# A change to a kernel

A Trainium2 kernel in raw Bass. Each change is traced through the code before it is run; then its result is given, and at the end why.

## The inputs

From the reference program:

~~~python
kernel_name = 'mk_conv_attn_hybrid_d4_conv_nchw256_r4_8990c9'
~~~

The reference program's inputs, by name, type and shape:

~~~text
x: float32 [32, 64, 16, 16]
L0_conv_dw0_w: float32 [64, 1, 3, 3]
L0_conv_dw0_s: float32 [64]
L0_conv_dw0_b: float32 [64]
L0_conv_f0_w1: float32 [128, 64, 1, 1]
L0_conv_f0_s1: float32 [128]
L0_conv_f0_b1: float32 [128]
L0_conv_f0_w2: float32 [64, 128, 1, 1]
L0_conv_f0_s2: float32 [64]
L0_conv_f0_b2: float32 [64]
L0_conv_wq: float32 [64, 64]
L0_conv_wkv: float32 [128, 64]
L0_conv_pos: float32 [1, 49, 64]
L0_conv_scale_p: float32 [1, 1, 64]
L0_conv_dwc_w: float32 [16, 1, 5, 5]
L0_conv_dwc_b: float32 [16]
L0_conv_proj_w: float32 [64, 64]
L0_conv_proj_b: float32 [64]
L0_conv_dw1_w: float32 [64, 1, 3, 3]
L0_conv_dw1_s: float32 [64]
L0_conv_dw1_b: float32 [64]
L0_conv_f1_w1: float32 [128, 64, 1, 1]
L0_conv_f1_s1: float32 [128]
L0_conv_f1_b1: float32 [128]
L0_conv_f1_w2: float32 [64, 128, 1, 1]
L0_conv_f1_s2: float32 [64]
L0_conv_f1_b2: float32 [64]
L1_conv_fc1_w: float32 [16, 64]
L1_conv_ln_g: float32 [16]
L1_conv_ln_b: float32 [16]
L1_conv_fc2_w: float32 [64, 16]
L1_conv_x_weight: float32 [1]
L2_attn_W_x: float32 [128, 64]
L2_attn_b_x: float32 [128]
L2_attn_W_slice: float32 [16, 16]
L2_attn_b_slice: float32 [16]
L2_attn_W_temp: float32 [1, 16]
L2_attn_b_temp: float32 [1]
L2_attn_W_out: float32 [64, 128]
L2_attn_b_out: float32 [64]
L2_ffn_U_i: float32 [64, 64]
L2_ffn_V_i: float32 [64, 64]
L2_ffn_b_i: float32 [64]
L2_ffn_U_f: float32 [64, 64]
L2_ffn_V_f: float32 [64, 64]
L2_ffn_b_f: float32 [64]
L2_ffn_U_c: float32 [64, 64]
L2_ffn_V_c: float32 [64, 64]
L2_ffn_b_c: float32 [64]
L2_ffn_U_o: float32 [64, 64]
L2_ffn_V_o: float32 [64, 64]
L2_ffn_b_o: float32 [64]
L3_attn_q_weight: float32 [64, 64]
L3_ffn_gate_w: float32 [64, 16]
L3_ffn_gate_b: float32 [16]
L3_ffn_w1: float32 [16, 64, 128]
L3_ffn_w2: float32 [16, 64, 128]
L3_ffn_w3: float32 [16, 128, 64]
~~~

## The kernel

This version passes the check below. Parts that the changes do not touch are left out, as marked.

~~~python
from contextlib import ExitStack
import numpy as np
import concourse.bass as bass
from concourse import mybir
ALU = mybir.AluOpType
ACT = mybir.ActivationFunctionType
AXX = mybir.AxisListType.X
F32 = mybir.dt.float32
F16 = mybir.dt.float16
BF16 = mybir.dt.bfloat16
P = 128
C = 64
B = 32
HB = B // 2
SIDE = 16
HW = SIDE * SIDE
COLS = HB * HW
TW = 512
TILES = COLS // TW
PADW = SIDE + 1
PADI = PADW * PADW
# ... lines 22 to 26 left out
E = 16
HID = 128
SEG = [(0, 7), (7, 7), (14, 2)]
XSCALE = 2.0 ** 10
LAYOUT = {
# ... lines 32 to 35 left out
    "rest": dict(dw1_w=9, dw1_s=1, dw1_b=1, f1_w1=256, f1_s1=1, f1_b1=1, f1_w2=256, f1_s2=1, f1_b2=1,
                 center=128, mean=128, pair=128, fold=128, group16=128, fc1=32, ln_g=32, ln_b=32, fc2=128,
# ... lines 38 to 43 left out
class StageSemaphores:
    def __init__(self, nc, prefix):
        self.nc, self.prefix, self.made = nc, prefix, []
    def __call__(self, name):
        self.made.append(self.nc.alloc_semaphore(f"{self.prefix}_{name}"))
        return self.made[-1]
    def __enter__(self):
        return self
    def __exit__(self, *_):
        self.nc.clear_and_free_semaphores(self.made)
        self.nc.all_engine_barrier()
class Mem:
    pass
def tile_of(ap, t):
    return ap[:, bass.ds(t * TW, TW)]
# ... lines 59 to 62 left out
def conv_ffn_stage(nc, m, layer, out, stats=None):
# ... lines 64 to 67 left out
    with ExitStack() as c:
        def sb(name, shape, dt=F32):
            return c.enter_context(nc.sbuf_tensor(f"L{layer}_{name}", shape, dt))
        sem = c.enter_context(StageSemaphores(nc, f"L{layer}"))
# ... lines 72 to 82 left out
        down_done, branch_ready, out_ready, stat_ready = (sem("down_done"), sem("branch_ready"),
                                                          sem("out_ready"), sem("stat_ready"))
        block = c.enter_context(nc.Block())
        if layer == 0:
            @block.sync
            def _(sp):
                xd = m.x.rearrange("(h g b) c n -> g h c b n", h=2, b=4)
                for g in range(4):
                    if g == 0:
                        sp.dma_start(m.chunk["conv0"][:], m.dram["conv0"]).then_inc(m.conv0_landed, 16)
                    for h in range(2):
                        sp.dma_start(xin[C * h:C * h + C, g * 1024:(g + 1) * 1024].rearrange(
                            "p (b n) -> p b n", b=4), xd[g, h]).then_inc(x_landed[g], 16)
                for name, s in (("attn", m.attn_landed), ("rest", m.rest_landed)):
                    sp.dma_start(m.chunk[name][:], m.dram[name]).then_inc(s, 16)
                sp.dma_start(m.w12[:], m.dram["w12"]).then_inc(m.moe_landed, 16)
                sp.dma_start(m.w3[:], m.dram["w3"]).then_inc(m.moe_landed, 16)
        @block.gpsimd
        def _(pool):
            if layer == 0:
                pool.memset(m.xpad[:], 0.0).then_inc(pad_zeroed, 1)
                pool.wait_ge(pad_zeroed, 1)
                for g in range(4):
                    pool.wait_ge(x_landed[g], 32)
                    for a in range(2):
                        pool.tensor_copy(padded(m.xpad, 2 * g + a, 0, 0),
                                         xin[:, (2 * g + a) * TW:(2 * g + a + 1) * TW].rearrange(
                                             "p (a r c) -> p a r c", a=2, r=SIDE)).then_inc(pad_ready, 1)
        @block.tensor
        def _(pe):
# ... lines 113 to 139 left out
        def _(act):
# ... lines 141 to 165 left out
        def _(dve):
# ... lines 167 to 176 left out
                dve.tensor_scalar(diag[:, q, :], p["ident"], taps[:, q:q + 1], None, ALU.mult)\
# ... lines 178 to 199 left out
def attention_stage(nc, m, x2):
# ... lines 201 to 205 left out
    with ExitStack() as c:
        def sb(name, shape, dt=F32):
            return c.enter_context(nc.sbuf_tensor(f"att_{name}", shape, dt))
        sem = c.enter_context(StageSemaphores(nc, "att"))
# ... lines 210 to 212 left out
        bias = sb("bias", [P, 1])
# ... lines 214 to 231 left out
        block = c.enter_context(nc.Block())
        bank = m.bank
# ... lines 234 to 237 left out
        def _(pool):
            pool.sem_inc(s["out_ready"], 1)
# ... lines 240 to 261 left out
        def _(pe):
# ... lines 263 to 340 left out
        def _(act):
# ... lines 342 to 366 left out
            def turned(i, n):
                act.wait_ge(s["qt_done"], U * i + n + 2)
                act.wait_ge(s["y_done"], U * i + n + 1)
                act.activation(qt[:, n % 2, :], bank[5][:, 0:P], ACT.Copy).then_inc(s["qt_ready"], 1)
# ... lines 371 to 381 left out
            with act.Fori(0, TILES // 2) as i:
# ... lines 383 to 402 left out
                for j, (u0, nu) in enumerate(chunks):
                    act.wait_ge(s["proj_done"], 5 * i + j + 1)
                    act.activation(proj[:, u0 * P:(u0 + nu) * P], bank[proj_bank[j]][:, 0:nu * P], ACT.Identity,
                                   bias=bias[:, 0:1]).then_inc(s["proj_ready"], 1)
        @block.vector
        def _(dve):
# ... lines 409 to 413 left out
            dve.tensor_tensor(inv_sc[:], sc[:, 2, :], sc[:, 3, :], ALU.add).then_inc(s["inv_ready"], 1)
# ... lines 415 to 420 left out
            dve.tensor_scalar(floor[:], inv_sc[:], 1e-6, None, ALU.mult).then_inc(s["inv_ready"], 1)
# ... lines 422 to 431 left out
                dve.tensor_tensor(b[:, 0], kps, over3(pos[:]), ALU.add).then_inc(s["inv_ready"], 1)
# ... lines 433 to 505 left out
def weight_scale_stage(nc, m):
    p = m.par
    with ExitStack() as c:
        sem = c.enter_context(StageSemaphores(nc, "ws"))
        top = c.enter_context(nc.sbuf_tensor("ws_top", [P, 4], F32))
        ones = c.enter_context(nc.sbuf_tensor("ws_ones", [1, P], F32))
        step, turned, spread = sem("step"), sem("turned"), sem("spread")
        block = c.enter_context(nc.Block())
        @block.tensor
        def _(pe):
            pe.wait_ge(step, 3)
            pe.transpose(m.bank[0][0:1, 0:P], top[:, 1:2], p["ident"]).then_inc(turned, 1)
            pe.wait_ge(step, 5)
            pe.matmul(m.bank[1][:, 0:1], ones[:], top[0:1, 3:4], start=True, stop=True).then_inc(spread, 1)
        @block.vector
        def _(dve):
# ... lines 522 to 540 left out
def whiten_stage(nc, m):
    p = m.par
    with ExitStack() as c:
        def sb(name, shape, dt=F32):
            return c.enter_context(nc.sbuf_tensor(f"wh_{name}", shape, dt))
        sem = c.enter_context(StageSemaphores(nc, "wh"))
# ... lines 547 to 564 left out
        ga, bias = sb("ga", [P, HB]), sb("bias", [P, HB])
# ... lines 566 to 572 left out
        block = c.enter_context(nc.Block())
        bank = m.bank
        @block.tensor
        def _(pe):
# ... lines 577 to 631 left out
        def _(act):
# ... lines 633 to 653 left out
        def _(dve):
# ... lines 655 to 661 left out
            dve.sem_inc(s["out_ready"], 4)
            for n in range(HB):
                ins = dve.bn_aggr(mv[:, n, :], m.stats[:, n, :])
# ... lines 665 to 684 left out
            dve.tensor_reduce(sums[:, 1:2], xv[:], AXX, ALU.add).then_inc(s["sums_ready"], 1)
# ... lines 686 to 731 left out
            link(dve.scalar_tensor_tensor(sigma[:], p["ident"], 1.0 / (B * HW), sigma[:], ALU.mult, ALU.add))
            link(dve.tensor_tensor(pw[:, 3, :], sigma[:], p["ident"], ALU.mult))
            dve.tensor_reduce(sums[:, 2:3], pw[:, 3, :], AXX, ALU.add).then_inc(s["trace_in"], 1)
# ... lines 735 to 738 left out
            dve.scalar_tensor_tensor(pw[:, 0, :], p["ident"], -0.5, pw[:, 3, :], ALU.mult, ALU.add)\
# ... lines 740 to 750 left out
            link(dve.tensor_tensor(bias[:], gate[:], b[:], ALU.mult))
            dve.wait_ge(s["wb_done"], 1)
            link(dve.tensor_tensor(bias[:], bias[:], bank[0][:, 0:HB], ALU.add))
            dve.sem_inc(s["b_ready"], 1)
            def matrix(n, k):
                dve.tensor_scalar(mat[:, k, :], wP[:], a[:, bass.ds(n, 1)], None, ALU.mult).then_inc(s["scaled"], 1)
                dve.wait_ge(s["scaled"], n + 1)
                dve.scalar_tensor_tensor(mat[:, k, :], p["ident"], ga[:, bass.ds(n, 1)], mat[:, k, :],
                                         ALU.mult, ALU.add).then_inc(s["mat_ready"], 1)
            dve.wait_ge(s["wp_ready"], 1)
            with dve.Fori(0, HB // 4) as i:
                for k in range(4):
                    dve.wait_ge(s["app_done"], 4 * i + 1)
                    matrix(4 * i + k, k)
                for k in range(4):
                    n = 4 * i + k
                    dve.wait_ge(s["app_done"], n + 2)
# ... lines 768 to 773 stand in the diff
    with ExitStack() as c:
# ... lines 775 to 781 stand in the diff
        ex = sb("ex", [P, 2, 2, TW])
        tot, f = sb("tot", [P, 2, 4]), sb("f", [P, 4, 4])
# ... lines 784 to 977 stand in the diff
    CH = STEPS * HB
    SC = 2.0 ** 12
    with ExitStack() as c:
        def sb(name, shape, dt=F32):
# ... lines 982 to 987 stand in the diff
        vs, rest = sb("vs", [P, 3, P]), sb("rest", [P, 3, P])
        vp = [sb(f"v{k}", [P, 3, P], BF16) for k in range(3)]
        gates, ig, cell, hc, tc = (sb("gates", [P, 3, HB]), sb("ig", [P, HB]), sb("cell", [P, HB]),
                                   sb("hc", [P, HB]), sb("tc", [P, HB]))
        og = sb("og", [P, HB])
        h1, h2 = sb("h1", [P, HB], F16), sb("h2", [P, HB], F16)
        names = ("split_step w_step u_ready centred sq_ready var_done std_ready inv_ready xn_ready zeros warm z_done "
                 "gates_ready ig_ready cell_ready tc_ready og_ready h1_ready h32_ready h2_ready hc_ready "
                 "out_ready").split()
        sem = c.enter_context(StageSemaphores(nc, "ls"))
        s = {n: sem(n) for n in names}
        block = c.enter_context(nc.Block())
        bank = m.bank
        xn_bt = xn[:, 0:COLS].rearrange("p (t b) -> p b t", b=HB)
        hs_bt = hs[:].rearrange("p (t b) -> p b t", b=HB)
        xa_bt = m.xa[:].rearrange("p (b t) -> p b t", b=HB)
        @block.tensor
        def _(pe):
            pe.sem_inc(s["var_done"], 1)
            with pe.Fori(0, TILES // 4) as i:
                for k in range(4):
                    pe.wait_ge(s["xn_ready"], 4 * i + 1)
                    pe.matmul(bank[k][:], p["center"], tile_of(m.xa, 4 * i + k), start=True, stop=True)\
                      .then_inc(s["centred"], 1)
                for k in range(4):
                    pe.wait_ge(s["sq_ready"], 4 * i + k + 1)
                    pe.matmul(bank[4 + k][:], p["mean"], sq[:, k, :], start=True, stop=True)\
                      .then_inc(s["var_done"], 1)
            def prepare(chunk, b, part):
                if part == 0:
                    pe.matmul(bank[b][:, 0:3 * CH], bias[0:3, :], p["gate_sel"][0:3, :], start=True, stop=False,
# ... lines 1019 to 1023 left out
            pe.wait_ge(s["xn_ready"], TILES + 1)
# ... lines 1025 to 1048 left out
        def _(act):
            act.activation(std[:, 0, 0:1], p["ident"][:, 0:1], ACT.Sqrt).then_inc(s["warm"], 1)
            act.wait_ge(s["warm"], 1)
            with act.Fori(0, TILES // 4) as i:
                for k in range(4):
                    act.wait_ge(s["centred"], 4 * i + k + 1)
                    act.wait_ge(s["var_done"], 4 * i + 1)
                    act.activation(sq[:, k, :], bank[k][:], ACT.Square).then_inc(s["sq_ready"], 1)
                for k in range(4):
                    act.wait_ge(s["var_done"], 4 * i + k + 2)
                    act.wait_ge(s["xn_ready"], 4 * i + 1)
                    act.activation(std[:, k, :], bank[4 + k][:], ACT.Sqrt, bias=m.eps5[:, 0:1])\
                       .then_inc(s["std_ready"], 1)
            act.wait_ge(s["xn_ready"], TILES + 1)
            act.activation(std[:, 0, 0:1], p["ident"][:, 0:1], ACT.Tanh).then_inc(s["warm"], 1)
            with act.Fori(0, HW // (2 * STEPS)) as i:
                for b in range(2):
                    for q in range(STEPS):
                        t = 2 * STEPS * i + STEPS * b + q
                        act.wait_ge(s["z_done"], t + 1)
                        act.activation(gates[:], bank[b][:, 3 * q * HB:3 * (q + 1) * HB].rearrange(
                            "p (g b) -> p g b", g=3), ACT.Tanh).then_inc(s["gates_ready"], 1)
                        act.wait_ge(s["cell_ready"], t + 1)
# ... lines 1072 to 1079 stand in the diff
            pool.wait_ge(s["split_step"], 2)
            pool.tensor_tensor(m.wp[1][:], scaled, m.wp[0][:], ALU.subtract).then_inc(s["split_step"], 1)
        @block.vector
        def _(dve):
            dve.sem_inc(s["xn_ready"], 1)
            count = [0]
            def link(ins):
                count[0] += 1
                ins.then_inc(s["w_step"], 1)
# ... lines 1089 to 1093 left out
            link(dve.tensor_scalar(bias[0:3, :], p["lstm_b"][0:3, :], p["lstm_half"][0:3, :], None, ALU.mult))
# ... lines 1095 to 1099 left out
            dve.memset(xn[:, COLS:COLS + CH], 0.0)
# ... lines 1101 to 1108 left out
            with dve.Fori(0, TILES // 4) as i:
                for k in range(4):
                    t = 4 * i + k
                    dve.wait_ge(s["std_ready"], t + 1)
                    dve.reciprocal(std[:, k, :], std[:, k, :]).then_inc(s["inv_ready"], 1)
                    dve.wait_ge(s["inv_ready"], t + 1)
                    dve.tensor_tensor(xn_bt[:, bass.ds(2 * t, 2), :], bank[k][:].rearrange("p (b t) -> p b t", b=2),
                                      std[:, k, :].rearrange("p (b t) -> p b t", b=2), ALU.mult)\
                       .then_inc(s["xn_ready"], 1)
            with dve.Fori(0, HW // (2 * STEPS)) as i:
                for b in range(2):
# ... lines 1120 to 1141 left out
                    dve.scalar_tensor_tensor(x, hs_bt[:, :, bass.ds(t0, STEPS)], 1.0 / SC, x, ALU.mult, ALU.add)\
                       .then_inc(s["out_ready"], 1)
def sigmoid_attention_stage(nc, m):
    p = m.par
    with ExitStack() as c:
        def sb(name, shape, dt=F32):
            return c.enter_context(nc.sbuf_tensor(f"sg_{name}", shape, dt))
        sem = c.enter_context(StageSemaphores(nc, "sg"))
        sq, std, xn = sb("sq", [P, 2, TW]), sb("std", [P, 2, TW]), sb("xn", [P, 2, TW])
# ... lines 1151 to 1155 left out
        s = {n: sem(n) for n in names}
        block = c.enter_context(nc.Block())
        bank = m.bank
        SB = (6, 7, 3)
        @block.tensor
        def _(pe):
# ... lines 1162 to 1167 left out
                    pe.matmul(bank[k][:], p["center"], tile_of(m.xa, 2 * i + k), start=True, stop=True)\
# ... lines 1169 to 1208 left out
        def _(act):
# ... lines 1210 to 1234 left out
        def _(dve):
            dve.sem_inc(s["xt_ready"], 1)
            dve.sem_inc(s["out_ready"], 1)
            dve.memset(qz[:], 0.0).then_inc(s["zeroed"], 1)
            with dve.Fori(0, TILES // 2) as i:
                for k in range(2):
                    t = 2 * i + k
                    dve.wait_ge(s["std_ready"], t + 1)
                    dve.reciprocal(std[:, k, :], std[:, k, :]).then_inc(s["inv_ready"], 1)
                    dve.wait_ge(s["inv_ready"], t + 1)
                    dve.tensor_tensor(xn[:, k, :], bank[k][:], std[:, k, :], ALU.mult).then_inc(s["xn_ready"], 1)
                for k in range(2):
                    t = 2 * i + k
                    dve.wait_ge(s["xt_done"], t + 1)
                    dve.wait_ge(s["v_done"], 4 * t + 1)
                    dve.tensor_copy(xt[:], bank[5][:]).then_inc(s["xt_ready"], 1)
                    dve.wait_ge(s["v_done"], 4 * t + 5)
                    x = tile_of(m.xa, t)
                    dve.tensor_tensor(x, bank[k][:], x, ALU.add).then_inc(s["out_ready"], 1)
def route_stage(nc, m):
    p = m.par
    G = TILES * 4 * 2
    with ExitStack() as c:
        def sb(name, shape, dt=F32):
            return c.enter_context(nc.sbuf_tensor(f"ro_{name}", shape, dt))
        sem = c.enter_context(StageSemaphores(nc, "ro"))
        sq, std, xn = sb("sq", [P, 2, TW]), sb("std", [P, 2, TW]), sb("xn", [P, 2, TW])
# ... lines 1262 to 1270 left out
        block = c.enter_context(nc.Block())
        bank = m.bank
        @block.tensor
        def _(pe):
# ... lines 1275 to 1278 left out
                    pe.matmul(bank[k][:], p["center"], tile_of(m.xa, 2 * i + k), start=True, stop=True)\
# ... lines 1280 to 1301 left out
        def _(act):
            act.activation(std[:, 0, 0:1], p["ident"][:, 0:1], ACT.Sqrt).then_inc(s["warm"], 1)
            act.wait_ge(s["warm"], 1)
            with act.Fori(0, TILES // 2) as i:
                for k in range(2):
                    act.wait_ge(s["centred"], 2 * i + k + 1)
                    act.activation(sq[:, k, :], bank[k][:], ACT.Square).then_inc(s["sq_ready"], 1)
                for k in range(2):
                    act.wait_ge(s["var_done"], 2 * i + k + 1)
                    act.activation(std[:, k, :], bank[2 + k][:], ACT.Sqrt, bias=m.eps5[:, 0:1])\
                       .then_inc(s["std_ready"], 1)
            act.wait_ge(s["exp_in"], 1)
            act.activation(e[:], lg[:], ACT.Exp).then_inc(s["e_ready"], 1)
            for t in range(TILES):
                act.wait_ge(s["dt_done"], t + 1)
                act.activation(dt[:, t, :], bank[6 + t % 2][0:2 * E, :], ACT.Copy).then_inc(s["dt_ready"], 1)
        @block.sync
        def _(sp):
            for t in range(TILES):
                sp.wait_ge(s["dt_ready"], t + 1)
                sp.dma_start(m.route[:, :, t, :].rearrange("h e n -> (h e) n"), dt[:, t, :])\
                  .then_inc(s["stored"], 16)
            sp.wait_ge(s["stored"], 16 * TILES)
        @block.vector
        def _(dve):
            dve.sem_inc(s["lg_ready"], 1)
            dve.sem_inc(s["xn_ready"], 1)
# ... lines 1329 to 1335 left out
                    dve.tensor_tensor(xn[:, k, :], bank[k][:], std[:, k, :], ALU.mult).then_inc(s["xn_ready"], 1)
# ... lines 1337 to 1380 left out
def expert_stage(nc, m):
    p = m.par
    with ExitStack() as c:
        def sb(name, shape, dt=F32):
            return c.enter_context(nc.sbuf_tensor(f"ex_{name}", shape, dt))
        sem = c.enter_context(StageSemaphores(nc, "ex"))
# ... lines 1387 to 1389 left out
        s = {n: sem(n) for n in ("warm", "up1_done", "up2_done", "gated_ready", "hid_ready", "down_done",
                                 "part_ready", "acc_ready")}
        d_landed = [sem(f"d_landed{k}") for k in range(2)]
        stored = [sem(f"stored{k}") for k in range(2)]
        block = c.enter_context(nc.Block())
        bank = m.bank
        N = 2 * E
        @block.sync
        def _(sp):
# ... lines 1399 to 1422 left out
        def _(pool):
            pool.sem_inc(s["acc_ready"], 2)
            with pool.Fori(0, TILES // 2) as i:
                for k in range(2):
                    t = 2 * i + k
                    pool.wait_ge(stored[k], 32 * i + 1)
                    for e in range(E):
                        pool.wait_ge(s["part_ready"], E * t + e + 3)
                        if e:
                            pool.wait_ge(s["acc_ready"], E * t + e + 2)
                        pool.tensor_tensor(acc[:, k, :], part[:, e % 2, :],
                                           acc[:, k, :] if e else tile_of(m.xa, t), ALU.add)\
                            .then_inc(s["acc_ready"], 1)
        @block.tensor
        def _(pe):
# ... lines 1438 to 1447 left out
            def down(t, n):
                e, h = n // 2, n % 2
                pe.wait_ge(s["hid_ready"], N * t + n + 3)
                if h == 0:
                    pe.wait_ge(s["part_ready"], E * t + e + 1)
# ... lines 1453 to 1462 left out
        def _(act):
            act.sem_inc(s["gated_ready"], 2)
            act.activation(gated[:, 0, 0:1], p["ident"][:, 0:1], ACT.Silu).then_inc(s["warm"], 1)
            act.wait_ge(s["warm"], 1)
            with act.Fori(0, TILES // 2) as i:
                for k in range(2):
                    for n in range(N):
                        r = N * (2 * i + k) + n
                        act.wait_ge(s["up1_done"], r + 1)
                        act.wait_ge(s["hid_ready"], r + 1)
                        act.activation(gated[:, n % 2, :], bank[n % 2][:], ACT.Silu, scale=m.unscale[:, 0:1])\
                           .then_inc(s["gated_ready"], 1)
        @block.vector
        def _(dve):
            dve.sem_inc(s["hid_ready"], 2)
            dve.sem_inc(s["part_ready"], 2)
            with dve.Fori(0, TILES // 2) as i:
                for k in range(2):
# ... lines 1481 to 1488 left out
                    def gather(e):
                        dve.wait_ge(s["down_done"], N * t + 2 * e + 3)
                        dve.wait_ge(s["acc_ready"], E * t + e + 1)
# ... lines 1492 to 1510 left out
def build(nc, x, dram, out):
    m = Mem()
    m.x, m.dram, m.out = x, dram, out
    with ExitStack() as c:
        m.chunk = {n: c.enter_context(nc.sbuf_tensor(f"par_{n}", [P, widths(n)], F32)) for n in LAYOUT}
        m.w12 = c.enter_context(nc.sbuf_tensor("w12", [P, 2 * E * HID], F32))
        m.w3 = c.enter_context(nc.sbuf_tensor("w3", [P, E * C], F32))
        m.xpad = c.enter_context(nc.sbuf_tensor("xpad", [P, (HB + 1) * PADI + 2 * PADW + 2], F32))
        m.xa = c.enter_context(nc.sbuf_tensor("xa", [P, COLS], F32))
        m.bank = [c.enter_context(nc.psum_tensor(f"bank{k}", [P, TW], F32)) for k in range(8)]
# ... lines 1521 to 1524 left out
        m.par = param_views(m)
        m.eps5 = m.par["eps5"]
        conv_ffn_stage(nc, m, 0, m.xa)
        attention_stage(nc, m, m.xa)
        m.stats = c.enter_context(nc.sbuf_tensor("stats", [P, HB, 6], F32))
        m.wrange = c.enter_context(nc.sbuf_tensor("wrange", [P, 2], F32))
        m.wscale = c.enter_context(nc.sbuf_tensor("wscale", [P, 1], F32))
        m.unscale = c.enter_context(nc.sbuf_tensor("unscale", [P, 1], F32))
# ... lines 1533 to 1538 stand in the diff
        sigmoid_attention_stage(nc, m)
        m.route = nc.dram_tensor("route", (2, E, TILES, TW), F32, kind="Internal").ap()
        m.xs = [c.enter_context(nc.sbuf_tensor(f"xs{h}", [P, COLS], F16)) for h in range(2)]
        route_stage(nc, m)
        expert_stage(nc, m)
def both(w, cols=None):
# ... lines 1545 to 1550 left out
def rows(v):
    return np.ascontiguousarray(np.broadcast_to(v[None, :], (P, v.size)))
# ... lines 1553 to 1566 left out
def lay_out(v):
# ... lines 1568 to 1621 left out
    q["b_x_row"] = rows(np.tile(v["L2_attn_b_x"], 2))
    q["w_slice"] = heads8(v["L2_attn_W_slice"].T)
    q["b_slice"] = np.tile(v["L2_attn_b_slice"], 8)[:, None]
# ... lines 1625 to 1668 left out
~~~

## The check

Each version is built for the chip and then run in the instruction-level simulator with its race detector on. The run must end, and the outputs must be finite and agree with the reference within bounds. A version can fail by a data race, a semaphore race, a deadlock, NaN or inf, wrong values, a read of memory that it has not written, or a refusal by the build. The simulator fills memory that was never written with NaN and refuses most reads of bytes that still belong to an earlier tile. The race detector takes semaphore waits and drains, with what follows from them, as order. Queue order serves between TensorE's matmuls and transposes, except in the row-tile case below; on another engine it does not order a compute instruction's write after an earlier compute instruction's read, whatever the distance. It also counts as data races, when nothing orders them, two engines on one PSUM bank and 32-partition quadrant, reads included; two matmuls from different row tiles of one tiling mode into one bank and quadrant; and two Pool instructions in which different Q7 cores both read or both write the same 16 partitions, the cores being counted from each operand's start partition. A wait on an engine's compute instruction covers its earlier compute instructions. Most reads of SBUF or PSUM bytes last written under another tensor's name are refused, padding included.

## Change 1, to the kernel above

~~~diff
--- before.py
+++ after.py
@@ -768,6 +768,51 @@
                     x = m.xa[:, bass.ds(n * HW, HW)]
                     dve.scalar_tensor_tensor(x, bank[k + 1][:, 0:HW], bias[:, bass.ds(n, 1)], x, ALU.add, ALU.add)\
                        .then_inc(s["out_ready"], 1)
+def layer_norm_stage(nc, m, prefix, out_tile):
+    p = m.par
+    with ExitStack() as c:
+        sem = c.enter_context(StageSemaphores(nc, prefix))
+        sq = c.enter_context(nc.sbuf_tensor(f"{prefix}_sq", [P, 4, TW], F32))
+        std = c.enter_context(nc.sbuf_tensor(f"{prefix}_std", [P, 4, TW], F32))
+        s = {n: sem(n) for n in ("warm", "centred", "sq_ready", "var_done", "std_ready", "inv_ready", "xn_ready")}
+        block = c.enter_context(nc.Block())
+        bank = m.bank
+        @block.tensor
+        def _(pe):
+            with pe.Fori(0, TILES // 4) as i:
+                for k in range(4):
+                    pe.wait_ge(s["xn_ready"], 4 * i + k + 1)
+                    pe.matmul(bank[k][:], p["center"], tile_of(m.xa, 4 * i + k), start=True, stop=True)\
+                      .then_inc(s["centred"], 1)
+                for k in range(4):
+                    pe.wait_ge(s["sq_ready"], 4 * i + k + 1)
+                    pe.matmul(bank[4 + k][:], p["mean"], sq[:, k, :], start=True, stop=True)\
+                      .then_inc(s["var_done"], 1)
+        @block.scalar
+        def _(act):
+            act.activation(std[:, 0, 0:1], p["ident"][:, 0:1], ACT.Sqrt).then_inc(s["warm"], 1)
+            act.wait_ge(s["warm"], 1)
+            with act.Fori(0, TILES // 4) as i:
+                for k in range(4):
+                    act.wait_ge(s["centred"], 4 * i + k + 1)
+                    act.activation(sq[:, k, :], bank[k][:], ACT.Square).then_inc(s["sq_ready"], 1)
+                for k in range(4):
+                    act.wait_ge(s["var_done"], 4 * i + k + 1)
+                    act.wait_ge(s["xn_ready"], 4 * i + k + 1)
+                    act.activation(std[:, k, :], bank[4 + k][:], ACT.Sqrt, bias=m.eps5[:, 0:1])\
+                       .then_inc(s["std_ready"], 1)
+        @block.vector
+        def _(dve):
+            dve.sem_inc(s["xn_ready"], 4)
+            with dve.Fori(0, TILES // 4) as i:
+                for k in range(4):
+                    t = 4 * i + k
+                    dve.wait_ge(s["std_ready"], t + 1)
+                    dve.reciprocal(std[:, k, :], std[:, k, :]).then_inc(s["inv_ready"], 1)
+                    dve.wait_ge(s["inv_ready"], t + 1)
+                    dve.tensor_tensor(out_tile(t), bank[k][:].rearrange("p (b t) -> p b t", b=2),
+                                      std[:, k, :].rearrange("p (b t) -> p b t", b=2), ALU.mult)\
+                       .then_inc(s["xn_ready"], 1)
 def slice_attention_stage(nc, m):
     p = m.par
     LOG_NEG_LOG_EPS = float(np.log(-np.log(np.float32(1e-6)), dtype=np.float32))
@@ -775,7 +820,7 @@
         def sb(name, shape, dt=F32):
             return c.enter_context(nc.sbuf_tensor(f"sl_{name}", shape, dt))
         b_slice = sb("b_slice", [P, 1])
-        sq, std, xn = sb("sq", [P, 2, TW]), sb("std", [P, 2, TW]), sb("xn", [P, 2, TW])
+        x = sb("x", [P, 2, TW])
         xps = sb("xps", [P, 2, TW])
         clip, logit = sb("clip", [P, 2, TW]), sb("logit", [P, 2, TW])
         negmax = sb("negmax", [P, 2, 2])
@@ -784,194 +829,236 @@
         xpt = sb("xpt", [P, 2, 4, 2 * P])
         et = sb("et", [P, 2, TW])
         gtm, bm = sb("gtm", [P, 4, P]), sb("bm", [P, 4, P])
-        names = ("bs_ready centred sq_ready var_done std_ready inv_ready xn_ready xp_done xps_ready lt_done "
-                 "clip1 clip2 clip3 logit_ready max_ready negmax_ready ex_ready xpt_done xpt_ready et_done "
-                 "et_ready gt_done gtm_ready b_done f_step bm_ready o_done out_ready warm").split()
+        names = ("x_ready bs_ready xp_done xps_ready lt_done clip1 clip2 inv_temp logit_ready max_ready negmax_ready "
+                 "ex_ready xpt_done xpt_ready et_done et_ready gt_done gtm_ready b_done f_step bm_ready o_done "
+                 "out_ready").split()
         sem = c.enter_context(StageSemaphores(nc, "sl"))
         s = {n: sem(n) for n in names}
         block = c.enter_context(nc.Block())
         bank = m.bank
-        XP, LG, TM = (4, 7), (2, 0), (3, 1)
+        XP, XT, TM, LG, ET, GT, OB = bank[0], bank[1], bank[2], bank[3:5], bank[5], bank[6], bank[7]
+        def run(engine, step):
+            step(-1, 1, True, False)
+            with engine.Fori(0, TILES // 2 - 1) as i:
+                for k in range(2):
+                    step(2 * i + k, k, True, True)
+            step(TILES - 2, 0, True, True)
+            step(TILES - 1, 1, False, True)
         @block.tensor
         def _(pe):
-            pe.sem_inc(s["xpt_done"], 1)
-            pe.sem_inc(s["gt_done"], 1)
-            pe.sem_inc(s["o_done"], 1)
-            pe.sem_inc(s["lt_done"], 1)
-            with pe.Fori(0, TILES // 2) as i:
-                pe.wait_ge(s["out_ready"], 2 * i + 1)
-                pe.wait_ge(s["logit_ready"], 4 * i + 1)
-                for k in range(2):
-                    pe.matmul(bank[k][:], p["center"], tile_of(m.xa, 2 * i + k), start=True, stop=True)\
-                      .then_inc(s["centred"], 1)
-                for k in range(2):
-                    pe.wait_ge(s["sq_ready"], 2 * i + k + 1)
-                    pe.matmul(bank[2 + k][:], p["mean"], sq[:, k, :], start=True, stop=True)\
-                      .then_inc(s["var_done"], 1)
-                for k in range(2):
-                    t = 2 * i + k
-                    pe.wait_ge(s["xn_ready"], 2 * i + 2)
-                    for h in range(2):
-                        pe.wait_ge(s["xps_ready"], 2 * t + 1)
-                        pe.wait_ge(s["gtm_ready"], 2 * i + 1)
-                        pe.wait_ge(s["bm_ready"], 2 * i + 1)
-                        pe.matmul(bank[XP[h]][:], p["w_x"][:, h * P:(h + 1) * P], xn[:, k, :],
-                                  start=True, stop=True).then_inc(s["xp_done"], 1)
-                    pe.wait_ge(s["xpt_ready"], 2 * t + 1)
-                    pe.wait_ge(s["et_ready"], 4 * i + 1)
+            def step(t, k, first, second):
+                u = t + 1
+                def x_of(q, n=1):
+                    return x[:, 1 - k, q * P:(q + n) * P]
+                def project(h):
+                    pe.wait_ge(s["x_ready"], u + 1)
+                    pe.wait_ge(s["xps_ready"], 2 * u + h + 1)
+                    pe.matmul(XP[:], p["w_x"][:, h * P:(h + 1) * P], x_of(0, 4), start=True, stop=True)\
+                      .then_inc(s["xp_done"], 1)
+                def project_by_token(j):
+                    pe.wait_ge(s["xpt_ready"], 2 * u + j + 1)
+                    for q in range(2):
+                        mm = pe.matmul(XT[:, q * 2 * P:(q + 1) * 2 * P], x_of(2 * j + q), p["w_x"],
+                                       start=True, stop=True)
+                    mm.then_inc(s["xpt_done"], 1)
+                def logits(h):
+                    pe.wait_ge(s["xps_ready"], 2 * u + h + 2)
+                    pe.wait_ge(s["clip1"], 2 * u + h + 1)
+                    pe.wait_ge(s["logit_ready"], 2 * u + h + 1)
+                    pe.matmul(TM[:], p["w_temp"], xps[:, h, :], start=True, stop=True)
+                    pe.matmul(LG[h][:], p["w_slice"], xps[:, h, :], start=True, stop=True)\
+                      .then_inc(s["lt_done"], 1)
+                def turn(h):
+                    pe.wait_ge(s["ex_ready"], 4 * t + 2 * h + 2 + 4)
+                    pe.wait_ge(s["et_ready"], 2 * t + h + 1)
                     for q in range(4):
-                        mm = pe.matmul(bank[5 + q // 2][:, (q % 2) * 2 * P:(q % 2 + 1) * 2 * P],
-                                       xn[:, k, q * P:(q + 1) * P], p["w_x"], start=True, stop=True)
-                        if q % 2:
-                            mm.then_inc(s["xpt_done"], 1)
-                    for h in range(2):
-                        pe.wait_ge(s["xps_ready"], 2 * t + h + 2)
-                        pe.wait_ge(s["logit_ready"], 2 * t + 1)
-                        pe.matmul(bank[TM[h]][:], p["w_temp"], xps[:, h, :], start=True, stop=True)
-                        pe.matmul(bank[LG[h]][:], p["w_slice"], xps[:, h, :], start=True, stop=True)\
-                          .then_inc(s["lt_done"], 1)
-                for k in range(2):
-                    t = 2 * i + k
-                    pe.wait_ge(s["xpt_ready"], 4 * i + 5)
-                    pe.wait_ge(s["et_ready"], 2 * t + 1)
-                    for h in range(2):
-                        pe.wait_ge(s["ex_ready"], 4 * t + 2 * h + 3)
-                        for q in range(4):
-                            mm = pe.transpose(bank[5 + h][:, q * P:(q + 1) * P], ex[:, k, h, q * P:(q + 1) * P],
-                                              p["ident"])
-                        mm.then_inc(s["et_done"], 1)
+                        mm = pe.transpose(ET[:, q * P:(q + 1) * P], ex[:, k, h, q * P:(q + 1) * P], p["ident"])
+                    mm.then_inc(s["et_done"], 1)
+                if first:
+                    project(0)
+                    project_by_token(0)
+                    project(1)
+                if second:
+                    turn(0)
+                if first:
+                    logits(0)
+                if second:
+                    turn(1)
+                if first:
+                    project_by_token(1)
+                if second:
                     pe.wait_ge(s["gtm_ready"], t + 1)
+                    pe.wait_ge(s["xpt_ready"], 2 * t + 3)
                     for h in range(2):
                         pe.wait_ge(s["et_ready"], 2 * t + h + 2)
                         for b in range(2):
                             for q in (2 * b, 2 * b + 1):
-                                mm = pe.matmul(bank[4][:, (2 * h + b) * P:(2 * h + b + 1) * P],
+                                mm = pe.matmul(GT[:, (2 * h + b) * P:(2 * h + b + 1) * P],
                                                xpt[:, k, q, h * P:(h + 1) * P], et[:, h, q * P:(q + 1) * P],
                                                start=(q == 2 * b), stop=(q == 2 * b + 1))
                     mm.then_inc(s["gt_done"], 1)
+                if first:
+                    logits(1)
+                if second:
                     pe.wait_ge(s["gtm_ready"], t + 2)
-                    pe.wait_ge(s["bm_ready"], t + 1)
+                    pe.wait_ge(s["out_ready"], t + 1)
                     for n in range(4):
-                        mm = pe.matmul(bank[7][:, n * P:(n + 1) * P], gtm[:, n, :],
+                        mm = pe.matmul(OB[:, n * P:(n + 1) * P], gtm[:, n, :],
                                        p["w_out"][:, (n // 2) * P:(n // 2 + 1) * P], start=True, stop=True)
                     mm.then_inc(s["b_done"], 1)
                     pe.wait_ge(s["bm_ready"], t + 2)
-                    pe.wait_ge(s["out_ready"], t + 1)
-                    pe.wait_ge(s["logit_ready"], 4 * i + 5)
                     for b in range(2):
                         for h in range(2):
-                            mm = pe.matmul(bank[2][:, b * HW:(b + 1) * HW], bm[:, 2 * h + b, :],
+                            mm = pe.matmul(OB[:, b * HW:(b + 1) * HW], bm[:, 2 * h + b, :],
                                            ex[:, k, h, b * HW:(b + 1) * HW], start=(h == 0), stop=(h == 1))
                     mm.then_inc(s["o_done"], 1)
+            run(pe, step)
         @block.scalar
         def _(act):
-            act.sem_inc(s["ex_ready"], 1)
+            act.sem_inc(s["xps_ready"], 1)
             act.sem_inc(s["et_ready"], 1)
-            act.sem_inc(s["xps_ready"], 1)
-            act.activation(std[:, 0, 0:1], p["ident"][:, 0:1], ACT.Sqrt).then_inc(s["warm"], 1)
-            act.wait_ge(s["warm"], 1)
-            with act.Fori(0, TILES // 2) as i:
-                for k in range(2):
-                    act.wait_ge(s["centred"], 2 * i + k + 1)
-                    act.activation(sq[:, k, :], bank[k][:], ACT.Square).then_inc(s["sq_ready"], 1)
-                for k in range(2):
-                    act.wait_ge(s["var_done"], 2 * i + k + 1)
-                    act.activation(std[:, k, :], bank[2 + k][:], ACT.Sqrt, bias=m.eps5[:, 0:1])\
-                       .then_inc(s["std_ready"], 1)
-                for k in range(2):
-                    t = 2 * i + k
+            act.sem_inc(s["ex_ready"], 4)
+            def step(t, k, first, second):
+                u = t + 1
+                def turned(h):
+                    act.wait_ge(s["et_done"], 2 * t + h + 1)
+                    act.wait_ge(s["gt_done"], t + 2)
+                    act.activation(et[:, h, :], ET[:], ACT.Copy).then_inc(s["et_ready"], 1)
+                def exponentials(h):
+                    act.wait_ge(s["negmax_ready"], 2 * u + h + 1)
+                    act.wait_ge(s["o_done"], u + 1)
+                    for b in range(2):
+                        act.activation(ex[:, 1 - k, h, b * HW:(b + 1) * HW], logit[:, h, b * HW:(b + 1) * HW],
+                                       ACT.Exp, bias=negmax[:, h, b:b + 1],
+                                       accum_out=tot[:, 1 - k, 2 * h + b:2 * h + b + 1]).then_inc(s["ex_ready"], 1)
+                if first:
                     for h in range(2):
-                        act.wait_ge(s["xp_done"], 2 * t + h + 1)
-                        act.wait_ge(s["lt_done"], 2 * t + 1)
-                        act.activation(xps[:, h, :], bank[XP[h]][:], ACT.Identity, bias=p["b_x"][:, 0:1])\
+                        act.wait_ge(s["xp_done"], 2 * u + h + 1)
+                        act.wait_ge(s["lt_done"], 2 * u + h + 1)
+                        act.activation(xps[:, h, :], XP[:], ACT.Identity, bias=p["b_x"][:, 0:1])\
                            .then_inc(s["xps_ready"], 1)
-                    for h in range(2):
-                        act.wait_ge(s["negmax_ready"], 2 * t + h + 1)
-                        act.wait_ge(s["o_done"], 2 * i + 1)
-                        for b in range(2):
-                            act.activation(ex[:, k, h, b * HW:(b + 1) * HW], logit[:, h, b * HW:(b + 1) * HW],
-                                           ACT.Exp, bias=negmax[:, h, b:b + 1],
-                                           accum_out=tot[:, k, 2 * h + b:2 * h + b + 1]).then_inc(s["ex_ready"], 1)
-                for k in range(2):
-                    t = 2 * i + k
-                    for h in range(2):
-                        act.wait_ge(s["et_done"], 2 * t + h + 1)
-                        act.wait_ge(s["gt_done"], t + 1)
-                        act.activation(et[:, h, :], bank[5 + h][:], ACT.Copy).then_inc(s["et_ready"], 1)
+                if second:
+                    turned(0)
+                    turned(1)
+                if first:
+                    exponentials(0)
+                    exponentials(1)
+            run(act, step)
         @block.vector
         def _(dve):
-            dve.sem_inc(s["xpt_ready"], 1)
-            dve.sem_inc(s["bm_ready"], 1)
-            dve.sem_inc(s["gtm_ready"], 1)
-            dve.sem_inc(s["logit_ready"], 1)
-            dve.sem_inc(s["out_ready"], 1)
+            for n, start in (("clip1", 1), ("logit_ready", 2), ("xpt_ready", 1), ("gtm_ready", 1), ("out_ready", 1),
+                             ("bm_ready", 1)):
+                dve.sem_inc(s[n], start)
             dve.tensor_scalar(b_slice[:], p["b_slice"], LOG_NEG_LOG_EPS, None, ALU.subtract).then_inc(s["bs_ready"], 1)
             dve.wait_ge(s["bs_ready"], 1)
-            with dve.Fori(0, TILES // 2) as i:
-                for k in range(2):
-                    t = 2 * i + k
-                    dve.wait_ge(s["std_ready"], t + 1)
-                    dve.reciprocal(std[:, k, :], std[:, k, :]).then_inc(s["inv_ready"], 1)
-                    dve.wait_ge(s["inv_ready"], t + 1)
-                    dve.wait_ge(s["xpt_done"], 4 * i + 1)
-                    dve.tensor_tensor(xn[:, k, :], bank[k][:], std[:, k, :], ALU.mult).then_inc(s["xn_ready"], 1)
-                for k in range(2):
-                    t = 2 * i + k
-                    for j in range(2):
-                        dve.wait_ge(s["xpt_done"], 2 * t + j + 2)
-                        if k == 0:
-                            dve.wait_ge(s["gt_done"], 2 * i + 1)
-                        dve.tensor_tensor(xpt[:, k, 2 * j:2 * j + 2, :],
-                                          bank[5 + j][:].rearrange("p (q n) -> p q n", q=2),
-                                          p["b_x_row"].unsqueeze(1).broadcast_to([P, 2, 2 * P]), ALU.add)\
-                           .then_inc(s["xpt_ready"], 1)
-                    for h in range(2):
-                        n = 2 * t + h
-                        dve.wait_ge(s["lt_done"], n + 2)
-                        dve.tensor_scalar(clip[:, h, :], bank[TM[h]][:], p["b_temp"][:, 0:1], 0.4, ALU.add, ALU.min)\
-                           .then_inc(s["clip1"], 1)
-                        dve.wait_ge(s["clip1"], n + 1)
-                        dve.tensor_scalar(clip[:, h, :], clip[:, h, :], -0.4, 0.5, ALU.max, ALU.add)\
-                           .then_inc(s["clip2"], 1)
-                        dve.wait_ge(s["clip2"], n + 1)
-                        dve.reciprocal(clip[:, h, :], clip[:, h, :]).then_inc(s["clip3"], 1)
-                        dve.wait_ge(s["clip3"], n + 1)
-                        dve.wait_ge(s["ex_ready"], 4 * t + 1)
-                        dve.scalar_tensor_tensor(logit[:, h, :], bank[LG[h]][:], b_slice[:, 0:1], clip[:, h, :],
-                                                 ALU.add, ALU.mult).then_inc(s["logit_ready"], 1)
-                        dve.wait_ge(s["logit_ready"], n + 2)
-                        dve.tensor_reduce(negmax[:, h, :], logit[:, h, :].rearrange("p (b n) -> p b n", b=2),
-                                          AXX, ALU.max).then_inc(s["max_ready"], 1)
-                        dve.wait_ge(s["max_ready"], n + 1)
-                        dve.tensor_scalar(negmax[:, h, :], negmax[:, h, :], -1.0, None, ALU.mult)\
-                           .then_inc(s["negmax_ready"], 1)
-                for k in range(2):
-                    t = 2 * i + k
-                    dve.wait_ge(s["ex_ready"], 4 * t + 5)
-                    dve.reciprocal(f[:, 0, :], tot[:, k, :]).then_inc(s["f_step"], 1)
-                    dve.wait_ge(s["f_step"], 5 * t + 1)
-                    dve.tensor_tensor(f[:, 1, :], tot[:, k, :], f[:, 0, :], ALU.mult).then_inc(s["f_step"], 1)
-                    dve.wait_ge(s["f_step"], 5 * t + 2)
-                    dve.tensor_scalar(f[:, 1, :], f[:, 1, :], 1e-5, None, ALU.add).then_inc(s["f_step"], 1)
-                    dve.wait_ge(s["f_step"], 5 * t + 3)
-                    dve.reciprocal(f[:, 2, :], f[:, 1, :]).then_inc(s["f_step"], 1)
-                    dve.wait_ge(s["f_step"], 5 * t + 4)
-                    dve.tensor_tensor(f[:, 2, :], f[:, 2, :], f[:, 0, :], ALU.mult).then_inc(s["f_step"], 1)
-                    dve.wait_ge(s["f_step"], 5 * t + 5)
-                    dve.tensor_tensor(f[:, 3, :], f[:, 2, :], f[:, 0, :], ALU.mult)
-                    dve.wait_ge(s["gt_done"], t + 2)
-                    dve.tensor_tensor(gtm[:], bank[4][:].rearrange("p (n g) -> p n g", n=4),
+            def step(t, k, first, second):
+                u = t + 1
+                def tokens(j):
+                    dve.wait_ge(s["xpt_done"], 2 * u + j + 1 + 3)
+                    dve.wait_ge(s["gt_done"], u + 1)
+                    dve.tensor_tensor(xpt[:, 1 - k, 2 * j:2 * j + 2, :], XT[:].rearrange("p (q n) -> p q n", q=2),
+                                      p["b_x_row"].unsqueeze(1).broadcast_to([P, 2, 2 * P]), ALU.add)\
+                       .then_inc(s["xpt_ready"], 1)
+                def clips(h):
+                    n = 2 * u + h
+                    dve.wait_ge(s["lt_done"], n + 3)
+                    dve.tensor_scalar(clip[:, h, :], TM[:], p["b_temp"][:, 0:1], 0.4, ALU.add, ALU.min)\
+                       .then_inc(s["clip1"], 1)
+                    if second and h == 0:
+                        normaliser(0)
+                    dve.wait_ge(s["clip1"], n + 2)
+                    dve.tensor_scalar(clip[:, h, :], clip[:, h, :], -0.4, 0.5, ALU.max, ALU.add)\
+                       .then_inc(s["clip2"], 1)
+                    if second and h == 0:
+                        normaliser(1)
+                    dve.wait_ge(s["clip2"], n + 1)
+                    dve.reciprocal(clip[:, h, :], clip[:, h, :]).then_inc(s["inv_temp"], 1)
+                def scaled(h):
+                    n = 2 * u + h
+                    dve.wait_ge(s["inv_temp"], n + 1)
+                    dve.wait_ge(s["ex_ready"], 4 * u + 2 * h + 2)
+                    dve.scalar_tensor_tensor(logit[:, h, :], LG[h][:], b_slice[:, 0:1], clip[:, h, :],
+                                             ALU.add, ALU.mult).then_inc(s["logit_ready"], 1)
+                def largest(h):
+                    n = 2 * u + h
+                    dve.wait_ge(s["logit_ready"], n + 3)
+                    dve.tensor_reduce(negmax[:, h, :], logit[:, h, :].rearrange("p (b n) -> p b n", b=2),
+                                      AXX, ALU.max).then_inc(s["max_ready"], 1)
+                    dve.wait_ge(s["max_ready"], n + 1)
+                    dve.tensor_scalar(negmax[:, h, :], negmax[:, h, :], -1.0, None, ALU.mult)\
+                       .then_inc(s["negmax_ready"], 1)
+                def normaliser(j):
+                    if j:
+                        dve.wait_ge(s["f_step"], 6 * t + j)
+                    else:
+                        dve.wait_ge(s["ex_ready"], 4 * t + 8)
+                    if j == 0:
+                        ins = dve.reciprocal(f[:, 0, :], tot[:, k, :])
+                    elif j == 1:
+                        ins = dve.tensor_tensor(f[:, 1, :], tot[:, k, :], f[:, 0, :], ALU.mult)
+                    elif j == 2:
+                        ins = dve.tensor_scalar(f[:, 1, :], f[:, 1, :], 1e-5, None, ALU.add)
+                    elif j == 3:
+                        ins = dve.reciprocal(f[:, 2, :], f[:, 1, :])
+                    elif j == 4:
+                        ins = dve.tensor_tensor(f[:, 2, :], f[:, 2, :], f[:, 0, :], ALU.mult)
+                    else:
+                        ins = dve.tensor_tensor(f[:, 3, :], f[:, 2, :], f[:, 0, :], ALU.mult)
+                    ins.then_inc(s["f_step"], 1)
+                if first:
+                    tokens(0)
+                    clips(0)
+                elif second:
+                    normaliser(0)
+                    normaliser(1)
+                if second:
+                    normaliser(2)
+                if first:
+                    scaled(0)
+                if second:
+                    normaliser(3)
+                if first:
+                    tokens(1)
+                if second:
+                    normaliser(4)
+                if first:
+                    largest(0)
+                if second:
+                    normaliser(5)
+                    dve.wait_ge(s["gt_done"], t + 3)
+                    dve.wait_ge(s["bm_ready"], t + 1)
+                    dve.tensor_tensor(gtm[:], GT[:].rearrange("p (n g) -> p n g", n=4),
                                       p["headmask"].unsqueeze(1).broadcast_to([P, 4, P]), ALU.mult)\
                        .then_inc(s["gtm_ready"], 1)
+                if first:
+                    clips(1)
+                if second:
                     dve.wait_ge(s["b_done"], t + 1)
-                    dve.wait_ge(s["gtm_ready"], t + 2)
-                    dve.tensor_tensor(bm[:], bank[7][:].rearrange("p (n g) -> p n g", n=4),
+                    dve.wait_ge(s["f_step"], 6 * t + 6)
+                    dve.wait_ge(s["o_done"], t + 2)
+                    dve.tensor_tensor(bm[:], OB[:].rearrange("p (n g) -> p n g", n=4),
                                       f[:, 3, :].unsqueeze(2).broadcast_to([P, 4, P]), ALU.mult)\
                        .then_inc(s["bm_ready"], 1)
-                    dve.wait_ge(s["o_done"], t + 2)
-                    x = tile_of(m.xa, t)
-                    dve.scalar_tensor_tensor(x, bank[2][:], p["b_out"][:, 0:1], x, ALU.add, ALU.add)\
+                if first:
+                    scaled(1)
+                    largest(1)
+                if second:
+                    dve.wait_ge(s["o_done"], t + 3)
+                    xa = tile_of(m.xa, t)
+                    dve.scalar_tensor_tensor(xa, OB[:], p["b_out"][:, 0:1], xa, ALU.add, ALU.add)\
                        .then_inc(s["out_ready"], 1)
+            run(dve, step)
+        @block.gpsimd
+        def _(pool):
+            pool.sem_inc(s["lt_done"], 2)
+            pool.sem_inc(s["gt_done"], 2)
+            pool.sem_inc(s["o_done"], 2)
+            pool.sem_inc(s["xpt_done"], 3)
+            with pool.Fori(0, TILES // 2) as i:
+                for k in range(2):
+                    t = 2 * i + k
+                    pool.wait_ge(s["xpt_done"], 2 * t + 1)
+                    pool.tensor_copy(x[:, k, :], tile_of(m.xn, t)).then_inc(s["x_ready"], 1)
 def lstm_stage(nc, m):
     p = m.par
     STEPS = 8
@@ -982,6 +1069,7 @@
             return c.enter_context(nc.sbuf_tensor(f"ls_{name}", shape, dt))
         xn = sb("xn", [P, COLS + CH])
         hs = sb("hs", [P, COLS])
+        wscaled = sb("wscaled", [P, 2 * E * HID])
         sq, std = sb("sq", [P, 4, TW]), sb("std", [P, 4, TW])
         u = sb("u", [P, 3, P])
         bias = sb("bias", [P, P])
@@ -1072,8 +1160,7 @@
                         act.activation(tc[:], cell[:], ACT.Tanh).then_inc(s["tc_ready"], 1)
         @block.gpsimd
         def _(pool):
-            n = 2 * E * HID
-            scaled = m.xpad[:, 0:n]
+            scaled = wscaled[:]
             pool.tensor_scalar(scaled, m.w12[:], m.wscale[:, 0:1], None, ALU.mult).then_inc(s["split_step"], 1)
             pool.wait_ge(s["split_step"], 1)
             pool.tensor_copy(m.wp[0][:], scaled).then_inc(s["split_step"], 1)
@@ -1533,6 +1620,10 @@
         conv_ffn_stage(nc, m, 1, m.xa, m.stats)
         weight_scale_stage(nc, m)
         whiten_stage(nc, m)
+        m.xn = m.xpad[:, 0:COLS]
+        def normed(t):
+            return tile_of(m.xn, t).rearrange("p (b t) -> p b t", b=2)
+        layer_norm_stage(nc, m, "ln2", normed)
         slice_attention_stage(nc, m)
         m.wp = [c.enter_context(nc.sbuf_tensor(f"wp{q}", [P, 2 * E * HID], F16)) for q in range(2)]
         lstm_stage(nc, m)
~~~

### Trace

1. The hunks, in the diff's order.
 - New `layer_norm_stage`: `sq`, `std` of [P,4,512]; banks 0-7; seven semaphores; output through `out_tile`.
 - `slice_attention_stage` buffers: `sq, std, xn` go, `x` [P,2,512] comes; the semaphore names change.
 - Slice engines: a `run` helper skews the tiles (front half of tile u=t+1 beside the back half of tile t). Banks are XP 0, XT 1, TM 2, LG 3-4, ET 5, GT 6, OB 7. Pool gains credits and a copy into `x`.
 - `lstm_stage`: `wscaled` [P,4096] replaces `m.xpad[:, 0:n]`.
 - `build`: `m.xn` is `m.xpad[:, 0:COLS]`; `normed` and the new stage call are added.

2. Layer norm, TILES = 4096/512 = 8, so two trips. `dve.sem_inc(s["xn_ready"], 4)`. On trip 0 PE waits 1..4, met by the credit. On trip 1 it waits 5..8; tile k's multiply brings 4+k+1 = 5+k. So bank k is rewritten after its DVE read. The ScalarE Square of bank k precedes that through sq_ready, var_done and std_ready.
 - `sq[:, k]` on trip 1: ScalarE already waited var_done k+1 on trip 0, so the mean matmul has read it.
 - `std[:, k]` on trip 1: the `xn_ready` wait 5+k follows the multiply's read.
 - Bank 4+k on trip 1: sq_ready 5+k comes from a ScalarE instruction later than the trip 0 Sqrt.
 - The in-place reciprocal is fenced by inv_ready. No engine pair shares a bank unordered.

3. Is `m.xn` written under its name before it is read? DVE writes eight tiles of 512 through `normed(t)`, covering columns 0..4095 of `xpad`, and Pool reads the same columns as `xpad`. The tensor holds 17*289+36 = 4949 columns. Conv layer 1 is finished by its block and `all_engine_barrier`, and so is the layer norm before the slice stage. The output shape [P,2,256] matches the rearranged bank and `std`. Normalising all tiles first does not alter values, because each slice tile adds only into its own tile of `xa`.

4. Trip arithmetic of `run`: step(-1,1) front only; three Fori trips give t=0..5; then t=6 with k=0, and t=7 with k=1 back only. Front tiles are u=0..7 in slot 1-k: u=0 slot 0, u=1 slot 1. Back tile t uses slot k: t=0 slot 0. They agree.

5. Pool and `x`. Pool copies tile t after `xpt_done` 2t+1, with credit 3: t=0 needs 1, t=1 needs 3, t=2 needs 5 = 3+2, so both `project_by_token` calls of tile 0 are done. `project(1)` stands before the second one on PE, so it is covered. PE waits `x_ready` u+1. At t=7 the wait is 15 = 3+12, tiles 0..5. The copy is SBUF to SBUF, legal on Pool, and its partitions start at 0 on both sides.

6. Could credits from Pool on PE's semaphores make a semaphore race?
 - `xpt_done`: PE's first increment follows `x_ready`, from Pool after its credits.
 - `lt_done`: the first logits need xps_ready 2, whose ScalarE instruction waited lt_done 1, which only the credit can meet.
 - `gt_done`: the first GT needs et_ready 2, after ScalarE waited gt_done 2.
 - `o_done`: PE needs `ex`, and ScalarE waited o_done 1 first.

 Every PE increment therefore follows the credit, and no early wait has two possible sources.

7. Front-half banks.
 - XP: `project(h)` waits xps_ready 2u+h+1 with credit 1, exactly all earlier reads. `xps[:, h]` is rewritten after lt_done 2u+h+1 with credit 2: u=1,h=0 needs 3, the first logits of tile 0.
 - XT: xpt_ready 2u+j+1 with credit 1 gives every earlier `tokens`. `xpt` slot: gt_done u+1 with credit 2; u=2 needs 3, GT of tile 0.
 - TM: clip1 2u+h+1 with credit 1. LG[h]: logit_ready 2u+h+1 with credit 2; u=1,h=0 needs 3, the first `scaled`. DVE reads after lt_done n+3, the n+1st logits; it rides on the LG matmul after the TM one.

8. Softmax side. `logit[:, h]` is overwritten after ex_ready 4u+2h+2, credit 4: u=1,h=0 needs 6, both exponentials of head 0. The same wait protects `negmax`. `clip[:, h]` is rewritten after DVE waited logit_ready n+3 in `largest`. `ex` and `tot` of u=2 wait o_done 3 = 2+1, the output matmuls of tile 0, after its bm and normaliser.

9. Back half.
 - ET: `turn` needs ex_ready 4t+2h+6 and et_ready 2t+h+1; `turned` needs gt_done t+2, so `et` of t-1 has been read.
 - GT: gtm_ready t+1 guards the bank; xpt_ready 2t+3 is 1+2(t+1). At t=7 this is 17, the final total. The paired matmuls run group by group, so the Trainium skill's warning about two open groups in one bank does not bite, and OB's groups are sequential too.
 - OB: b waits out_ready t+1; bm waits b_done t+1; o waits bm_ready t+2; the residual add waits o_done t+3. One user at a time.
 - `gtm`: DVE waited b_done t in the previous step, before the rewrite. `bm`: o_done t+2 means o of t-1.

10. Does `normaliser(5)` overwrite `f[:, 3, :]` while bm of t-1 reads it? The bm_ready wait stands after it, in the gtm block. However, the previous step's residual add waited o_done t+2, and that PE matmul waited bm_ready t+1. Bm of t-1 is finished, so this closes. `f[:, 0..2]` are closed by the f_step 6(t-1)+6 wait before that bm. Steps 0..5 each wait 6t+j, or ex_ready 4t+8 for j=0. The last tile runs 0..5 once each as well, with 0 and 1 under `elif second`.

11. Deadlock, a middle step t=2, u=3. PE: proj0, tok0, proj1, turn0, logits0, turn1, tok1, GT, logits1, b, o. ScalarE: xps0, xps1, turned0, turned1, exps. DVE: tokens0, clips0, scaled0, tokens1, largest0, gtm, clips1, bm, scaled1, largest1, out.
 - turn1 needs turned0, after xps1, whose lt_done 8 is logits1 of u=2: done.
 - logits1 needs clip1 8, clips0 of u=3, before gtm on DVE.
 - gtm needs tokens1, fed by tok1 before GT.
 - clips1 needs logits1, which does not need gtm. bm needs b, which needs gtm.
 - exps1 needs largest1, after bm; next step's turn0 takes it. exps0 needs o_done 4, o of t=1.

 No cycle. The first step (proj0, tok0, proj1, logits0, tok1, logits1) and the last drain likewise.

12. `wscaled` is 16 KiB, allocated in the lstm scope. Pool writes it whole, waits split_step 1, then reads it. Printed lstm buffers come to about 75 KiB, and the globals w12, w3, xpad, xa, wp to about 71 KiB. The parameter chunk widths are partly left out, so the total cannot be formed; about 60 KiB stays for them out of the 208 KiB the Trainium skill gives as usable. The slice stage shrinks by 8 KiB.

13. Weighing. No fault was met. The riskiest access is `f[:, 3, :]` rewritten before the bm_ready wait, closed by `dve.wait_ge(s["o_done"], t + 3)` of the step before. Remaining doubts are the unseen chunk sizes and the rearrange of a dynamic slice in `normed`. The forecast is a pass.

Verdict before the run: it passes the check (chance of passing: 88 in 100).

### Result

The version passed the check.

## Why change 1 passed

A near version deadlocked:

~~~text
DeadlockException: Deadlock detected!
simulate(): machine quiescent with 7 timeline(s) still parked — deadlock:
  Core 0: DVE waits for ACT, ACT waits for PE, PE waits for DVE.
  The program has branches, so an instruction said to be still to come may never run.
  Core 0: DVE is stuck at I-2815 (Reciprocal, kernel.py:811): ln2_std_ready (Sem108) is 0 and must be >= 1. ACT I-2790 (Activation, kernel.py:802) would add 1, but comes 6 instructions after I-2779, where ACT is stuck; 3 more instructions would add to it.
[cut]
~~~

From that version to this one:

~~~diff
--- before.py
+++ after.py
@@ -804,5 +804,5 @@
         @block.vector
         def _(dve):
-            dve.sem_inc(s["xn_ready"], 1)
+            dve.sem_inc(s["xn_ready"], 4)
             with dve.Fori(0, TILES // 4) as i:
                 for k in range(4):
~~~

The easiest place to break is the credit at the head of the new layer norm: `dve.sem_inc(s["xn_ready"], 4)`. On trip 0 PE's four centring matmuls wait `xn_ready` at 1, 2, 3 and 4, and no multiply has run. ScalarE issues all four Squares before the first Sqrt of its loop, so DVE's first reciprocal, and with it the first increment of `xn_ready` by a multiply, lies behind all four matmuls. The credit must therefore be 4. On trip 1 the waits 5 to 8 are 4 plus k+1 multiplies, so each bank is rewritten only after its DVE read.

With a credit of 1, matmul 0 passes and matmul 1 waits for 2. The message shows the loop: DVE is stuck at the Reciprocal with `ln2_std_ready` 0 against 1, ScalarE is stuck before the Activation that would add 1, and PE waits for DVE. The message does not print the PE instruction; it is likely the second matmul's `xn_ready` wait, with ScalarE likely on `centred`. The deciding rule comes from the code: starting credit must cover every wait that precedes the first real increment. The message confirms it. The slice stage's skewed credits (`xpt_done` 3, `ex_ready` 4, `lt_done` 2) also balance.

On a chip. No chip run of this version is shown, and a pass in the simulator leaves that open.

The trace in hindsight. The forecast was right. Step 2 decided it: "On trip 0 PE waits 1..4, met by the credit", with trip 1 at 5 to 8. Step 11 is false in one clause, "next step's turn0 takes it": `turn(0)` waits `ex_ready` 4t+6, which the first head's exponentials meet; it is `turn(1)`, at 4t+8, that needs the second head's. The order still has no cycle. Step 12 is false in "about 75 KiB": the printed lstm buffers add to 74048 bytes, 72.3 KiB, leaving about 64 KiB. That step rested on left-out chunk widths; the pass settles that the space suffices and that the build accepts the dynamic slice in `normed`.

To carry over. When a stage is regrouped so that several tiles pass one engine before the first tile's closing increment, check that the starting credit covers every wait ahead of that increment, then check that the next trip's waits still cover the buffer reads.
